# A change to a kernel

A Trainium2 kernel in Tile for eight cores. Each change is traced through the code before it is run; then its result is given, and at the end why.

## The inputs

From the reference program:

~~~python
kernel_name = 'mk_conv_preact_d1_conv_nhwc768_8fdda3'
_drawn_inputs = setup_float32
def setup_float32(seed: int = 0):
    np.random.seed(seed)
    _w = jnp.asarray
    def _rec_inputs():
        import jax
        import jax.numpy as jnp
        _gk = jax.random.key(0)
        x = 7.572e-06 + 1 * jax.random.normal(jax.random.fold_in(_gk, 1), (64, 14, 14, 768), jnp.float32)
        return x
    x = _rec_inputs()
    def _L0_conv_setup():
        import jax, jax.numpy as jnp
        import numpy as np
        B, H, W = (64, 14, 14)
        DIM, NH, LORA = (768, 12, 4)
        HD = DIM // NH
        key = jax.random.key(0)
        ks = jax.random.split(key, 12)
        s = 0.02
        return {'x': jax.random.normal(ks[0], (B, H, W, DIM), dtype=jnp.float32), 'qkv_w': jax.random.normal(ks[1], (3 * DIM, DIM), dtype=jnp.float32) * s, 'qkv_b': jax.random.normal(ks[2], (3 * DIM,), dtype=jnp.float32) * s, 'proj_w': jax.random.normal(ks[3], (DIM, DIM), dtype=jnp.float32) * s, 'proj_b': jax.random.normal(ks[4], (DIM,), dtype=jnp.float32) * s, 'la_q': jax.random.normal(ks[5], (LORA, DIM), dtype=jnp.float32) * s, 'lb_q': jax.random.normal(ks[6], (DIM, LORA), dtype=jnp.float32) * s, 'la_v': jax.random.normal(ks[7], (LORA, DIM), dtype=jnp.float32) * s, 'lb_v': jax.random.normal(ks[8], (DIM, LORA), dtype=jnp.float32) * s, 'rel_pos_h': jax.random.normal(ks[9], (2 * H - 1, HD), dtype=jnp.float32) * s, 'rel_pos_w': jax.random.normal(ks[10], (2 * W - 1, HD), dtype=jnp.float32) * s}
    _L0_conv_all = _L0_conv_setup()
    _L0_conv_in = {k: v for k, v in _L0_conv_all.items() if k in ('qkv_w', 'qkv_b', 'proj_w', 'proj_b', 'la_q', 'lb_q', 'la_v', 'lb_v', 'rel_pos_h', 'rel_pos_w', )}
    del _L0_conv_all
    return {
        "x": x,
        "L0_conv_qkv_w": _L0_conv_in["qkv_w"],
        "L0_conv_qkv_b": _L0_conv_in["qkv_b"],
        "L0_conv_proj_w": _L0_conv_in["proj_w"],
        "L0_conv_proj_b": _L0_conv_in["proj_b"],
        "L0_conv_la_q": _L0_conv_in["la_q"],
        "L0_conv_lb_q": _L0_conv_in["lb_q"],
        "L0_conv_la_v": _L0_conv_in["la_v"],
        "L0_conv_lb_v": _L0_conv_in["lb_v"],
        "L0_conv_rel_pos_h": _L0_conv_in["rel_pos_h"],
        "L0_conv_rel_pos_w": _L0_conv_in["rel_pos_w"],
    }
def setup_float32(seed=0):
    import zlib
    import numpy as np
    out = dict(_drawn_inputs(seed))
    spreads = {}
    factors = {'L0_conv_qkv_b': 5.121,
     'L0_conv_proj_b': 2.778,
     'L0_conv_la_q': 8.0,
     'L0_conv_lb_q': 8.0,
     'L0_conv_la_v': 8.0,
     'L0_conv_lb_v': 8.0,
     'L0_conv_rel_pos_h': 8.0,
     'L0_conv_rel_pos_w': 8.0}
    for name, (base, spread) in spreads.items():
        noise = np.random.default_rng([zlib.crc32(name.encode()), seed]).standard_normal(out[name].shape)
        drawn = base * np.exp(spread * noise) if base else spread * noise
        out[name] = jnp.asarray(drawn.astype(out[name].dtype))
    for name, factor in factors.items():
        out[name] = (out[name] * factor).astype(out[name].dtype)
    return out
def setup_inputs():
    return {k: jnp.asarray(v).astype(jnp.bfloat16) for k, v in setup_float32(0).items()}
~~~

## The kernel

This version passes the check below.

~~~python
import numpy as np
import concourse.bass as bass
import concourse.tile as tile
from concourse import mybir
from concourse.replica_groups import get_cc_xor_peer_info
BF = mybir.dt.bfloat16
F32 = mybir.dt.float32
ALU = mybir.AluOpType
ACTF = mybir.ActivationFunctionType
P = 128
D = 768
NC = 6
NH = 12
HD = 64
T = 196
NI = 8
NT = NI * T
G = 2
GT = G * T
NJ = 13
N_CORES = 8
EPS = 1e-5
def input_shard_spec():
    return {"x": (("core_a", "core_b", "hbm"), None, None, None)}
def rows_of(j):
    return min(P, NT - j * P)
def kernel(tc, ins, outs):
    nc = tc.nc
    x = ins["x"]
    out = outs[0]
    xf = x[:, :, :, :].rearrange("b h w c -> (b h w) c")
    of = out[:, :, :, :].rearrange("b h w c -> (b h w) c")
    ident_np = np.eye(P, dtype=np.float32)
    gm = np.zeros((P, NC, 32), np.float32)
    gt = np.zeros((32, NC, P), np.float32)
    for c in range(NC):
        for p in range(P):
            g = (c * P + p) // 24
            gm[p, c, g] = 1.0 / 48.0
            gt[g, c, p] = 1.0
    oh = np.zeros((64, T), np.float32)
    for k in range(T):
        oh[k // 14, k] = 1.0
        oh[14 + k % 14, k] = 1.0
    rev = np.zeros((P, 27), np.float32)
    for r in range(27):
        rev[r, 26 - r] = 1.0
    d_ident = nc.inline_tensor(ident_np, name="c_ident")
    d_gm = nc.inline_tensor(gm.reshape(P, NC * 32), name="c_gm")
    d_gt = nc.inline_tensor(gt.reshape(32, NC * P), name="c_gt")
    d_oh = nc.inline_tensor(np.concatenate([oh, oh], 0), name="c_oh")
    d_rev = nc.inline_tensor(rev, name="c_rev")
    land = nc.dram_tensor("land", [N_CORES - 1, NT, D], BF)
    with (
        tc.tile_pool(name="const", bufs=1) as const,
        tc.tile_pool(name="big", bufs=1) as big,
        tc.tile_pool(name="work", bufs=2) as work,
        tc.tile_pool(name="raw", bufs=4) as raw,
        tc.tile_pool(name="ps_st", bufs=2, space=bass.MemoryType.PSUM) as ps_st,
        tc.tile_pool(name="ps_mm", bufs=2, space=bass.MemoryType.PSUM) as ps_mm,
        tc.tile_pool(name="ps_po", bufs=2, space=bass.MemoryType.PSUM) as ps_po,
    ):
        def mm(name="mm"):
            return ps_mm.tile([P, 512], F32, tag="mm", name=name)
        xs = big.tile([P, NJ, D], BF, name="xs")
        wq = ins["L0_conv_qkv_w"]
        wp = ins["L0_conv_proj_w"]
        ident_f = const.tile([P, P], F32, name="ident_f")
        nc.gpsimd.dma_start(out=ident_f[:], in_=d_ident[:, :])
        def load_x(eng, j0, j1):
            if j1 == NJ:
                n = rows_of(NJ - 1)
                eng.dma_start(out=xs[:n, NJ - 1, :], in_=xf[(NJ - 1) * P :, :])
                j1 -= 1
            if j1 > j0:
                eng.dma_start(out=xs[:, j0:j1, :], in_=xf[j0 * P : j1 * P, :].rearrange("(j p) c -> p j c", p=P))
        def load_w(eng, src, o):
            t = raw.tile([P, 3, D], BF, tag="wraw", name="wraw")
            eng.dma_start(out=t[:], in_=src[o * 384 : (o + 1) * 384, :].rearrange("(k p) c -> p k c", p=P))
            return t
        load_x(nc.sync, 0, 2)
        load_x(nc.scalar, 2, 4)
        wtiles = [None] * 6
        lb = const.tile([P, 2, NC, 4], BF, name="lb")
        la = const.tile([P, 2, D], BF, name="la")
        relp = const.tile([P, 2, 2, HD], BF, name="relp")
        bqkv = const.tile([P, 18], BF, name="bqkv")
        oh_f = const.tile([P, T], F32, name="oh_f")
        rev_f = const.tile([P, 27], F32, name="rev_f")
        gm_s = const.tile([P, NC, 32], F32, name="gm_s")
        gt_s = const.tile([32, NC, P], F32, name="gt_s")
        nc.vector.memset(la[:], 0.0)
        nc.vector.memset(relp[:], 0.0)
        wtiles[0] = load_w(nc.sync, wq, 0)
        nc.gpsimd.dma_start(out=lb[:, 0], in_=ins["L0_conv_lb_q"][:, :].rearrange("(c p) r -> p c r", p=P))
        nc.gpsimd.dma_start(out=la[:4, 0, :], in_=ins["L0_conv_la_q"][:, :])
        nc.gpsimd.dma_start(out=gm_s[:], in_=d_gm[:, :].rearrange("p (c g) -> p c g", c=NC))
        nc.gpsimd.dma_start(out=gt_s[:], in_=d_gt[:, :].rearrange("g (c p) -> g c p", c=NC))
        wtiles[1] = load_w(nc.scalar, wq, 1)
        wtiles[2] = load_w(nc.sync, wq, 2)
        wtiles[3] = load_w(nc.scalar, wq, 3)
        nc.gpsimd.dma_start(out=bqkv[:], in_=ins["L0_conv_qkv_b"][:].rearrange("(o p) -> p o", p=P))
        nc.gpsimd.dma_start(out=oh_f[:], in_=d_oh[:, :])
        nc.gpsimd.dma_start(out=rev_f[:], in_=d_rev[:, :])
        for d in range(2):
            nc.gpsimd.dma_start(out=relp[:27, 0, d], in_=ins["L0_conv_rel_pos_h"][:, :])
            nc.gpsimd.dma_start(out=relp[:27, 1, d], in_=ins["L0_conv_rel_pos_w"][:, :])
        nc.gpsimd.dma_start(out=lb[:, 1], in_=ins["L0_conv_lb_v"][:, :].rearrange("(c p) r -> p c r", p=P))
        nc.gpsimd.dma_start(out=la[:4, 1, :], in_=ins["L0_conv_la_v"][:, :])
        wtiles[4] = load_w(nc.sync, wq, 4)
        wtiles[5] = load_w(nc.sync, wq, 5)
        load_x(nc.sync, 4, 7)
        load_x(nc.sync, 7, 10)
        load_x(nc.sync, 10, NJ)
        ptiles = [load_w(nc.sync, wp, 0), load_w(nc.sync, wp, 1)]
        bias_bc = const.tile([P, D], F32, name="bias_bc")
        pb_row = const.tile([P, D], BF, name="pb_row")
        nc.gpsimd.dma_start(out=pb_row[:], in_=ins["L0_conv_proj_b"][:].rearrange("(a c) -> a c", a=1).broadcast_to([P, D]))
        ident = const.tile([P, P], BF, name="ident")
        nc.vector.tensor_copy(ident[:], ident_f[:])
        rev_b = const.tile([P, 27], BF, name="rev_b")
        nc.vector.tensor_copy(rev_b[:], rev_f[:])
        bias_f = const.tile([P, 18], F32, name="bias_f")
        nc.vector.tensor_copy(bias_f[:, 0:6], bqkv[:, 0:6])
        nc.vector.tensor_scalar(bias_f[:, 6:12], bqkv[:, 6:12], 0.125, None, ALU.mult)
        mhalf = const.tile([32, G], F32, name="mhalf")
        nc.vector.memset(mhalf[:], -0.5)
        Ka = [big.tile([P, NC, 2, GT], BF, name=f"Ka{b}") for b in range(2)]
        Va = [big.tile([98, G, 2, NH, 65], BF, name=f"Va{b}") for b in range(2)]
        for b in range(2):
            for lo, e in ((64, 0), (0, 1)):
                nc.gpsimd.tensor_copy(
                    Ka[b][lo : lo + 64, :, e, :].rearrange("p c (g t) -> p c g t", g=G),
                    oh_f[lo : lo + 64, None, None, :].broadcast_to([64, NC, G, T]),
                )
            nc.gpsimd.memset(Va[b][:, :, :, :, 64:65], 1.0)
        xT = big.tile([P, NC, NT], BF, name="xT")
        def transpose_x(j):
            n = rows_of(j)
            ps = ps_mm.tile([P, NC, P], BF, tag="mm", name="xt_ps")
            for c in range(NC):
                nc.tensor.transpose(ps[:, c, :n], xs[:n, j, c * P : (c + 1) * P], ident[:n, :n])
            nc.scalar.copy(xT[:, :, j * P : j * P + n], ps[:, :, :n])
        def group_norm(g):
            st = work.tile([P, NC, G, 6], F32, name="gn_st")
            for i in range(G):
                for c in range(NC):
                    t0 = (g * G + i) * T
                    nc.vector.bn_stats(out=st[:, c, i, :], in_=xT[:, c, t0 : t0 + T])
            s6 = st[:].rearrange("p c i (h s) -> p (c i) h s", h=2)
            ex = work.tile([P, NC * G, 2, 2], F32, name="gn_ex")
            nc.vector.tensor_copy(ex[:, :, :, 0], s6[:, :, :, 1])
            sq = work.tile([P, NC * G, 2], F32, name="gn_sq")
            nc.vector.tensor_tensor(sq[:], s6[:, :, :, 1], s6[:, :, :, 1], ALU.mult)
            nc.vector.scalar_tensor_tensor(ex[:, :, :, 1], s6[:, :, :, 2], 1.0 / 98.0, sq[:], ALU.mult, ALU.add)
            gp = mm("gn_ps")
            for c in range(NC):
                nc.tensor.matmul(gp[:32, : G * 4], gm_s[:, c, :], ex[:, c * G : (c + 1) * G].rearrange("p i h s -> p (i h s)"),
                                 start=(c == 0), stop=(c == NC - 1))
            gs = work.tile([32, G, 2, 2], F32, name="gn_gs")
            nc.vector.tensor_copy(gs[:].rearrange("p i h s -> p (i h s)"), gp[:32, : G * 4])
            ms = work.tile([32, G, 2], F32, name="gn_ms")
            nc.vector.tensor_tensor(ms[:], gs[:, :, 0, :], gs[:, :, 1, :], ALU.add)
            v = work.tile([32, G], F32, name="gn_v")
            nc.vector.tensor_tensor(v[:], ms[:, :, 0], ms[:, :, 0], ALU.mult)
            nc.vector.tensor_tensor(v[:], ms[:, :, 1], v[:], ALU.subtract)
            ab = work.tile([32, G, 2], F32, name="gn_ab")
            nc.vector.tensor_scalar(v[:], v[:], EPS, None, ALU.add)
            nc.gpsimd.tensor_tensor(ab[:, :, 0], v[:], mhalf[:], ALU.pow)
            nc.vector.scalar_tensor_tensor(ab[:, :, 1], ms[:, :, 0], -1.0, ab[:, :, 0], ALU.mult, ALU.mult)
            bp = mm("gn_bp")
            for c in range(NC):
                nc.tensor.matmul(bp[:, c * G * 2 : (c + 1) * G * 2], gt_s[:, c, :], ab[:].rearrange("p i s -> p (i s)"),
                                 start=True, stop=True)
            sb = work.tile([P, NC, G, 2], F32, name="gn_sb")
            nc.vector.tensor_copy(sb[:].rearrange("p c i s -> p (c i s)"), bp[:, : NC * G * 2])
            for i in range(G):
                for c in range(NC):
                    t0 = (g * G + i) * T
                    nc.vector.tensor_scalar(xT[:, c, t0 : t0 + T], xT[:, c, t0 : t0 + T],
                                            sb[:, c, i, 0:1], sb[:, c, i, 1:2], ALU.mult, ALU.add)
        wT = big.tile([P, NC, 3 * D], BF, name="wT")
        wpT = big.tile([P, NC, D], BF, name="wpT")
        lbT = const.tile([P, 2, D], BF, name="lbT")
        nc.vector.memset(lbT[:], 0.0)
        for j in range(4):
            transpose_x(j)
        for a in range(2):
            for h in range(2):
                ps = ps_mm.tile([P, 3, P], BF, tag="mm", name="lb_ps")
                for c in range(3):
                    nc.tensor.transpose(ps[:4, c, :], lb[:, a, h * 3 + c, :], ident[:])
                nc.vector.tensor_copy(lbT[:4, a, h * 384 : (h + 1) * 384], ps[:4].rearrange("r c p -> r (c p)"))
        flip = [0]
        def evac(dst, src, scale=None):
            flip[0] ^= 1
            if flip[0]:
                if scale is None:
                    nc.scalar.copy(dst, src)
                else:
                    nc.scalar.mul(dst, src, scale)
            else:
                if scale is None:
                    nc.vector.tensor_copy(dst, src)
                else:
                    nc.vector.tensor_scalar(dst, src, scale, None, ALU.mult)
        def prep_w(tiles, dst, base, lora, scale):
            for c in range(NC):
                ps = mm("w_ps")
                if lora is not None:
                    a, o0 = lora
                    nc.tensor.matmul(ps[:, :384], la[:, a, c * P : (c + 1) * P], lbT[:, a, o0 : o0 + 384], start=True, stop=False)
                for k in range(3):
                    nc.tensor.matmul(ps[:, k * P : (k + 1) * P], tiles[:, k, c * P : (c + 1) * P], ident[:],
                                     start=(lora is None and k == 0), stop=(k == 2))
                evac(dst[:, c, base : base + 384], ps[:, :384], scale)
        for h in range(2):
            prep_w(wtiles[h], wT, h * 384, (0, h * 384), None)
        for h in range(2):
            prep_w(wtiles[2 + h], wT, D + h * 384, None, 0.125)
        relT = const.tile([P, 2, 27], BF, name="relT")
        for a in range(2):
            ps = mm("rel_ps")
            nc.tensor.matmul(ps[:, :27], relp[:, a].rearrange("p d c -> p (d c)"), rev_b[:], start=True, stop=True)
            nc.vector.tensor_copy(relT[:, a, :], ps[:, :27])
        rst = const.tile([P, 2, 14, P], BF, name="rst")
        nc.gpsimd.memset(rst[:], 0.0)
        for a in range(2):
            for u in range(14):
                s = 13 - u
                nc.gpsimd.tensor_copy(rst[64:128, a, u, a * 14 : a * 14 + 14], relT[64:128, a, s : s + 14])
                nc.gpsimd.tensor_copy(rst[0:64, a, u, 64 + a * 14 : 64 + a * 14 + 14], relT[0:64, a, s : s + 14])
        for h in range(2):
            prep_w(wtiles[4 + h], wT, 2 * D + h * 384, (1, h * 384), None)
        aoT = big.tile([P, NC, NT], BF, name="aoT")
        def qkv(g, Qa):
            b = g % 2
            xn = xT[:, :, g * GT : (g + 1) * GT]
            for oc in range(12):
                ps = mm("qk_ps")
                for c in range(NC):
                    nc.tensor.matmul(ps[:, :GT], wT[:, c, oc * P : (oc + 1) * P], xn[:, c, :], start=(c == 0), stop=(c == NC - 1))
                cc = oc % 6
                if oc < 6:
                    nc.scalar.activation(Qa[:, cc, 0, :], ps[:, :GT], ACTF.Identity, bias=bias_f[:, oc : oc + 1])
                    nc.vector.tensor_copy(Qa[64:128, cc, 1, :], Qa[64:128, cc, 0, :])
                else:
                    nc.vector.tensor_scalar(Ka[b][0:64, cc, 0, :], ps[0:64, :GT], bias_f[0:64, oc : oc + 1], None, ALU.add)
                    nc.vector.tensor_scalar(Ka[b][64:128, cc, 1, :], ps[64:128, :GT], bias_f[64:128, oc : oc + 1], None, ALU.add)
            for i in range(G):
                for k in range(2):
                    t0 = i * T + k * 98
                    for n in range(2):
                        ps = mm("v_ps")
                        for c in range(NC):
                            nc.tensor.matmul(ps[:98, :384], xn[:, c, t0 : t0 + 98], wT[:, c, 2 * D + n * 384 : 2 * D + (n + 1) * 384],
                                             start=(c == 0), stop=(c == NC - 1))
                        nc.scalar.copy(Va[b][:, i, k, n * 6 : (n + 1) * 6, 0:64], ps[:98, :384].rearrange("p (h d) -> p h d", h=6))
        def rel(g, Qa):
            for cc in range(NC):
                ps = mm("rl_ps")
                o4 = ps[:, :GT].rearrange("p (i h w) -> p i h w", i=G, h=14)
                r4 = Qa[:, cc, 0, :].rearrange("p (i h w) -> p i h w", i=G, h=14)
                for a in range(2):
                    for u in range(14):
                        o = o4[:, :, u, :] if a == 0 else o4[:, :, :, u]
                        r = r4[:, :, u, :] if a == 0 else r4[:, :, :, u]
                        nc.tensor.matmul(o, rst[:, a, u, :], r, start=(a == 0 and u == 0), stop=(a == 1 and u == 13),
                                         skip_group_check=True)
                nc.scalar.copy(Qa[64:128, cc, 0, :], ps[64:128, :GT])
                nc.vector.tensor_copy(Qa[0:64, cc, 1, :], ps[0:64, :GT])
        def attention(g, i, Qa):
            b = g % 2
            t0 = i * T
            tg = (g * G + i) * T
            ao = work.tile([P, 2, D], BF, name="ao")
            for half in range(2):
                po = [ps_po.tile([P, 512], F32, tag="po", name="po") for _ in range(2)]
                for pc in range(3):
                    cc = half * 3 + pc
                    st = ps_st.tile([P, 2, 512], F32, tag="st", name="st")
                    for e in range(2):
                        for k in range(2):
                            nc.tensor.matmul(st[:98, e, k * T : (k + 1) * T], Ka[b][:, cc, e, t0 + k * 98 : t0 + (k + 1) * 98],
                                             Qa[:, cc, e, t0 : t0 + T], start=True, stop=True)
                    pt = work.tile([98, 2, 2, T], BF, name="pt", bufs=3)
                    nc.scalar.activation(pt[:].rearrange("p e k t -> p e (k t)"), st[:98, :, : 2 * T], ACTF.Exp)
                    for qc, (q0, qn) in enumerate(((0, 128), (128, 68))):
                        for e in range(2):
                            hh = pc * 2 + e
                            for k in range(2):
                                nc.tensor.matmul(po[qc][:qn, hh * 65 : (hh + 1) * 65], pt[:, e, k, q0 : q0 + qn],
                                                 Va[b][:, i, k, cc * 2 + e, :], start=(k == 0), stop=(k == 1))
                for qc, (q0, qn) in enumerate(((0, 128), (128, 68))):
                    pv = po[qc][:qn, :390].rearrange("p (h d) -> p h d", h=6)
                    rc = work.tile([P, 6, 1], F32, name="rc", bufs=4)
                    nc.vector.reciprocal(rc[:qn], pv[:, :, 64:65])
                    nc.vector.tensor_tensor(ao[:qn, qc, half * 384 : (half + 1) * 384].rearrange("p (h d) -> p h d", h=6),
                                            pv[:, :, 0:64], rc[:qn].broadcast_to([qn, 6, 64]), ALU.mult)
                ps = ps_mm.tile([P, 3, T], BF, tag="mm", name="at_ps")
                for f in range(3):
                    for qc, (q0, qn) in enumerate(((0, 128), (128, 68))):
                        nc.tensor.transpose(ps[:, f, q0 : q0 + qn], ao[:qn, qc, half * 384 + f * P : half * 384 + (f + 1) * P], ident[:qn, :qn])
                nc.vector.tensor_copy(aoT[:, half * 3 : (half + 1) * 3, tg : tg + T], ps[:])
        def project(j):
            n = rows_of(j)
            for h in range(2):
                ps = mm("pr_ps")
                for f in range(NC):
                    nc.tensor.matmul(ps[:n, :384], aoT[:, f, j * P : j * P + n], wpT[:, f, h * 384 : (h + 1) * 384],
                                     start=(f == 0), stop=(f == NC - 1))
                nc.vector.tensor_tensor(xs[:n, j, h * 384 : (h + 1) * 384], ps[:n, :384], xs[:n, j, h * 384 : (h + 1) * 384], ALU.add)
        def bias_setup():
            for h in range(2):
                prep_w(ptiles[h], wpT, h * 384, None, None)
            for h in range(2):
                ps = mm("b_ps")
                for f in range(NC):
                    nc.tensor.matmul(ps[:, :384], bqkv[:, 12 + f : 13 + f].broadcast_to([P, P]), wpT[:, f, h * 384 : (h + 1) * 384],
                                     start=(f == 0), stop=(f == NC - 1))
                nc.vector.tensor_tensor(bias_bc[:, h * 384 : (h + 1) * 384], ps[:, :384], pb_row[:, h * 384 : (h + 1) * 384], ALU.add)
        def add_bias(j):
            n = rows_of(j)
            nc.gpsimd.tensor_tensor(xs[:n, j, :], xs[:n, j, :], bias_bc[:n, :], ALU.add)
        def new_q():
            return big.tile([P, NC, 2, GT], BF, name="Qa", tag="Qa", bufs=2)
        NG = NI // G
        group_norm(0)
        Qs = [new_q()]
        qkv(0, Qs[0])
        rel(0, Qs[0])
        for j in range(4, NJ):
            transpose_x(j)
        for g in range(1, NG):
            group_norm(g)
        bias_setup()
        for j in range(NJ):
            add_bias(j)
        done_j = 0
        for g in range(NG):
            for i in range(G):
                attention(g, i, Qs[g])
                while (done_j + 1) * P <= (g * G + i + 1) * T or (g == NG - 1 and i == G - 1 and done_j < NJ):
                    project(done_j)
                    done_j += 1
                if i == 0 and g + 1 < NG:
                    Qs.append(new_q())
                    qkv(g + 1, Qs[g + 1])
                    rel(g + 1, Qs[g + 1])
        eng = [mybir.EngineType.Pool, mybir.EngineType.SP]
        with tc.collective(replica_groups=[list(range(N_CORES))], shared_outs=[land[:, :, :]], sems=NJ) as cc_:
            for arm in tc.SwitchCoreId(eng, n=512):
                r = arm.logical % N_CORES
                if r:
                    peer = get_cc_xor_peer_info(arm.logical, r, node_id_4=arm.node_id_4)
                    for j in range(NJ):
                        n = rows_of(j)
                        cc_.remote_dma(land[r - 1, j * P : j * P + n, :], xs[:n, j, :], remote_sem=cc_.sems[j],
                                       pid=peer.peer_pid, routing_id=peer.peer_routing_id, dma_engine_mask=peer.peer_dma_mask)
                    cc_.wait_entry_barrier(synchronizes=[])
                else:
                    cc_.wait_entry_barrier(synchronizes=[])
                    inc = sum(get_cc_xor_peer_info(arm.logical + q, q, node_id_4=arm.node_id_4).peer_dma_mask.bit_count() for q in range(1, N_CORES))
                    for j in range(NJ):
                        n = rows_of(j)
                        nc.sync.dma_start(out=of[j * P : j * P + n, :], in_=xs[:n, j, :])
                        cc_.wait_inc(cc_.sems[j], inc, acquire=[land[:, j * P : j * P + n, :]])
                        nc.sync.dma_start(out=of[NT:, :].rearrange("(r t) c -> r t c", t=NT)[:, j * P : j * P + n, :],
                                          in_=land[:, j * P : j * P + n, :])
~~~

## The check

Each version is built for the chip and then run in the instruction-level simulator with its race detector on. The run must end, and the outputs must be finite and agree with the reference within bounds. A version can fail by a data race, a semaphore race, a deadlock, NaN or inf, wrong values, a read of memory that it has not written, or a refusal by the build. The simulator fills memory that was never written with NaN and refuses most reads of bytes that still belong to an earlier tile. Tile gives a tile its slot at its first write; tiles of one tag take their slots in the order in which the code first writes them, while other ready work may be reordered; a deadlock over slots is found when the kernel is built.

## Change 1, to the kernel above

~~~diff
--- before.py
+++ after.py
@@ -1,3 +1,4 @@
+import ml_dtypes
 import numpy as np
 import concourse.bass as bass
 import concourse.tile as tile
@@ -21,7 +22,7 @@
 N_CORES = 8
 EPS = 1e-5
 def input_shard_spec():
-    return {"x": (("core_a", "core_b", "hbm"), None, None, None)}
+    return {}
 def rows_of(j):
     return min(P, NT - j * P)
 def kernel(tc, ins, outs):
@@ -45,11 +46,12 @@
     rev = np.zeros((P, 27), np.float32)
     for r in range(27):
         rev[r, 26 - r] = 1.0
-    d_ident = nc.inline_tensor(ident_np, name="c_ident")
+    bf = ml_dtypes.bfloat16
+    d_ident = nc.inline_tensor(ident_np.astype(bf), name="c_ident")
     d_gm = nc.inline_tensor(gm.reshape(P, NC * 32), name="c_gm")
     d_gt = nc.inline_tensor(gt.reshape(32, NC * P), name="c_gt")
-    d_oh = nc.inline_tensor(np.concatenate([oh, oh], 0), name="c_oh")
-    d_rev = nc.inline_tensor(rev, name="c_rev")
+    d_oh = nc.inline_tensor(np.concatenate([oh, oh], 0).astype(bf), name="c_oh")
+    d_rev = nc.inline_tensor(rev.astype(bf), name="c_rev")
     land = nc.dram_tensor("land", [N_CORES - 1, NT, D], BF)
     with (
         tc.tile_pool(name="const", bufs=1) as const,
@@ -65,33 +67,35 @@
         xs = big.tile([P, NJ, D], BF, name="xs")
         wq = ins["L0_conv_qkv_w"]
         wp = ins["L0_conv_proj_w"]
-        ident_f = const.tile([P, P], F32, name="ident_f")
-        nc.gpsimd.dma_start(out=ident_f[:], in_=d_ident[:, :])
+        ident = const.tile([P, P], BF, name="ident")
+        nc.sync.dma_start(out=ident[:], in_=d_ident[:, :])
         def load_x(eng, j0, j1):
             if j1 == NJ:
                 n = rows_of(NJ - 1)
-                eng.dma_start(out=xs[:n, NJ - 1, :], in_=xf[(NJ - 1) * P :, :])
+                eng.dma_start(out=xs[:n, NJ - 1, :], in_=xf[bass.ds(pid * NT + (NJ - 1) * P, n), :])
                 j1 -= 1
             if j1 > j0:
-                eng.dma_start(out=xs[:, j0:j1, :], in_=xf[j0 * P : j1 * P, :].rearrange("(j p) c -> p j c", p=P))
+                eng.dma_start(out=xs[:, j0:j1, :],
+                              in_=xf[bass.ds(pid * NT + j0 * P, (j1 - j0) * P), :].rearrange("(j p) c -> p j c", p=P))
         def load_w(eng, src, o):
             t = raw.tile([P, 3, D], BF, tag="wraw", name="wraw")
             eng.dma_start(out=t[:], in_=src[o * 384 : (o + 1) * 384, :].rearrange("(k p) c -> p k c", p=P))
             return t
-        load_x(nc.sync, 0, 2)
-        load_x(nc.scalar, 2, 4)
         wtiles = [None] * 6
         lb = const.tile([P, 2, NC, 4], BF, name="lb")
         la = const.tile([P, 2, D], BF, name="la")
         relp = const.tile([P, 2, 2, HD], BF, name="relp")
         bqkv = const.tile([P, 18], BF, name="bqkv")
-        oh_f = const.tile([P, T], F32, name="oh_f")
-        rev_f = const.tile([P, 27], F32, name="rev_f")
+        oh_f = const.tile([P, T], BF, name="oh_f")
+        rev_b = const.tile([P, 27], BF, name="rev_b")
         gm_s = const.tile([P, NC, 32], F32, name="gm_s")
         gt_s = const.tile([32, NC, P], F32, name="gt_s")
         nc.vector.memset(la[:], 0.0)
         nc.vector.memset(relp[:], 0.0)
-        wtiles[0] = load_w(nc.sync, wq, 0)
+        wtiles[0] = load_w(nc.scalar, wq, 0)
+        pid = nc.sync.partition_id()
+        load_x(nc.sync, 0, 2)
+        load_x(nc.sync, 2, 4)
         nc.gpsimd.dma_start(out=lb[:, 0], in_=ins["L0_conv_lb_q"][:, :].rearrange("(c p) r -> p c r", p=P))
         nc.gpsimd.dma_start(out=la[:4, 0, :], in_=ins["L0_conv_la_q"][:, :])
         nc.gpsimd.dma_start(out=gm_s[:], in_=d_gm[:, :].rearrange("p (c g) -> p c g", c=NC))
@@ -101,7 +105,7 @@
         wtiles[3] = load_w(nc.scalar, wq, 3)
         nc.gpsimd.dma_start(out=bqkv[:], in_=ins["L0_conv_qkv_b"][:].rearrange("(o p) -> p o", p=P))
         nc.gpsimd.dma_start(out=oh_f[:], in_=d_oh[:, :])
-        nc.gpsimd.dma_start(out=rev_f[:], in_=d_rev[:, :])
+        nc.gpsimd.dma_start(out=rev_b[:], in_=d_rev[:, :])
         for d in range(2):
             nc.gpsimd.dma_start(out=relp[:27, 0, d], in_=ins["L0_conv_rel_pos_h"][:, :])
             nc.gpsimd.dma_start(out=relp[:27, 1, d], in_=ins["L0_conv_rel_pos_w"][:, :])
@@ -116,14 +120,10 @@
         bias_bc = const.tile([P, D], F32, name="bias_bc")
         pb_row = const.tile([P, D], BF, name="pb_row")
         nc.gpsimd.dma_start(out=pb_row[:], in_=ins["L0_conv_proj_b"][:].rearrange("(a c) -> a c", a=1).broadcast_to([P, D]))
-        ident = const.tile([P, P], BF, name="ident")
-        nc.vector.tensor_copy(ident[:], ident_f[:])
-        rev_b = const.tile([P, 27], BF, name="rev_b")
-        nc.vector.tensor_copy(rev_b[:], rev_f[:])
         bias_f = const.tile([P, 18], F32, name="bias_f")
         nc.vector.tensor_copy(bias_f[:, 0:6], bqkv[:, 0:6])
         nc.vector.tensor_scalar(bias_f[:, 6:12], bqkv[:, 6:12], 0.125, None, ALU.mult)
-        mhalf = const.tile([32, G], F32, name="mhalf")
+        mhalf = const.tile([32, NI], F32, name="mhalf")
         nc.vector.memset(mhalf[:], -0.5)
         Ka = [big.tile([P, NC, 2, GT], BF, name=f"Ka{b}") for b in range(2)]
         Va = [big.tile([98, G, 2, NH, 65], BF, name=f"Va{b}") for b in range(2)]
@@ -141,44 +141,44 @@
             for c in range(NC):
                 nc.tensor.transpose(ps[:, c, :n], xs[:n, j, c * P : (c + 1) * P], ident[:n, :n])
             nc.scalar.copy(xT[:, :, j * P : j * P + n], ps[:, :, :n])
-        def group_norm(g):
-            st = work.tile([P, NC, G, 6], F32, name="gn_st")
-            for i in range(G):
+        def group_norm(i0, n, eng):
+            st = const.tile([P, NC, n, 6], F32, name=f"gn_st{i0}")
+            for i in range(n):
                 for c in range(NC):
-                    t0 = (g * G + i) * T
+                    t0 = (i0 + i) * T
                     nc.vector.bn_stats(out=st[:, c, i, :], in_=xT[:, c, t0 : t0 + T])
             s6 = st[:].rearrange("p c i (h s) -> p (c i) h s", h=2)
-            ex = work.tile([P, NC * G, 2, 2], F32, name="gn_ex")
+            ex = const.tile([P, NC * n, 2, 2], F32, name=f"gn_ex{i0}")
             nc.vector.tensor_copy(ex[:, :, :, 0], s6[:, :, :, 1])
-            sq = work.tile([P, NC * G, 2], F32, name="gn_sq")
+            sq = const.tile([P, NC * n, 2], F32, name=f"gn_sq{i0}")
             nc.vector.tensor_tensor(sq[:], s6[:, :, :, 1], s6[:, :, :, 1], ALU.mult)
             nc.vector.scalar_tensor_tensor(ex[:, :, :, 1], s6[:, :, :, 2], 1.0 / 98.0, sq[:], ALU.mult, ALU.add)
             gp = mm("gn_ps")
             for c in range(NC):
-                nc.tensor.matmul(gp[:32, : G * 4], gm_s[:, c, :], ex[:, c * G : (c + 1) * G].rearrange("p i h s -> p (i h s)"),
+                nc.tensor.matmul(gp[:32, : n * 4], gm_s[:, c, :], ex[:, c * n : (c + 1) * n].rearrange("p i h s -> p (i h s)"),
                                  start=(c == 0), stop=(c == NC - 1))
-            gs = work.tile([32, G, 2, 2], F32, name="gn_gs")
-            nc.vector.tensor_copy(gs[:].rearrange("p i h s -> p (i h s)"), gp[:32, : G * 4])
-            ms = work.tile([32, G, 2], F32, name="gn_ms")
+            gs = const.tile([32, n, 2, 2], F32, name=f"gn_gs{i0}")
+            nc.vector.tensor_copy(gs[:].rearrange("p i h s -> p (i h s)"), gp[:32, : n * 4])
+            ms = const.tile([32, n, 2], F32, name=f"gn_ms{i0}")
             nc.vector.tensor_tensor(ms[:], gs[:, :, 0, :], gs[:, :, 1, :], ALU.add)
-            v = work.tile([32, G], F32, name="gn_v")
+            v = const.tile([32, n], F32, name=f"gn_v{i0}")
             nc.vector.tensor_tensor(v[:], ms[:, :, 0], ms[:, :, 0], ALU.mult)
             nc.vector.tensor_tensor(v[:], ms[:, :, 1], v[:], ALU.subtract)
-            ab = work.tile([32, G, 2], F32, name="gn_ab")
+            ab = const.tile([32, n, 2], F32, name=f"gn_ab{i0}")
             nc.vector.tensor_scalar(v[:], v[:], EPS, None, ALU.add)
-            nc.gpsimd.tensor_tensor(ab[:, :, 0], v[:], mhalf[:], ALU.pow)
+            nc.gpsimd.tensor_tensor(ab[:, :, 0], v[:], mhalf[:, :n], ALU.pow)
             nc.vector.scalar_tensor_tensor(ab[:, :, 1], ms[:, :, 0], -1.0, ab[:, :, 0], ALU.mult, ALU.mult)
             bp = mm("gn_bp")
             for c in range(NC):
-                nc.tensor.matmul(bp[:, c * G * 2 : (c + 1) * G * 2], gt_s[:, c, :], ab[:].rearrange("p i s -> p (i s)"),
+                nc.tensor.matmul(bp[:, c * n * 2 : (c + 1) * n * 2], gt_s[:, c, :], ab[:].rearrange("p i s -> p (i s)"),
                                  start=True, stop=True)
-            sb = work.tile([P, NC, G, 2], F32, name="gn_sb")
-            nc.vector.tensor_copy(sb[:].rearrange("p c i s -> p (c i s)"), bp[:, : NC * G * 2])
-            for i in range(G):
+            sb = const.tile([P, NC, n, 2], F32, name=f"gn_sb{i0}")
+            nc.vector.tensor_copy(sb[:].rearrange("p c i s -> p (c i s)"), bp[:, : NC * n * 2])
+            for i in range(n):
                 for c in range(NC):
-                    t0 = (g * G + i) * T
-                    nc.vector.tensor_scalar(xT[:, c, t0 : t0 + T], xT[:, c, t0 : t0 + T],
-                                            sb[:, c, i, 0:1], sb[:, c, i, 1:2], ALU.mult, ALU.add)
+                    t0 = (i0 + i) * T
+                    eng(i).tensor_scalar(xT[:, c, t0 : t0 + T], xT[:, c, t0 : t0 + T],
+                                         sb[:, c, i, 0:1], sb[:, c, i, 1:2], ALU.mult, ALU.add)
         wT = big.tile([P, NC, 3 * D], BF, name="wT")
         wpT = big.tile([P, NC, D], BF, name="wpT")
         lbT = const.tile([P, 2, D], BF, name="lbT")
@@ -205,15 +205,17 @@
                 else:
                     nc.vector.tensor_scalar(dst, src, scale, None, ALU.mult)
         def prep_w(tiles, dst, base, lora, scale):
-            for c in range(NC):
-                ps = mm("w_ps")
-                if lora is not None:
-                    a, o0 = lora
-                    nc.tensor.matmul(ps[:, :384], la[:, a, c * P : (c + 1) * P], lbT[:, a, o0 : o0 + 384], start=True, stop=False)
-                for k in range(3):
-                    nc.tensor.matmul(ps[:, k * P : (k + 1) * P], tiles[:, k, c * P : (c + 1) * P], ident[:],
-                                     start=(lora is None and k == 0), stop=(k == 2))
-                evac(dst[:, c, base : base + 384], ps[:, :384], scale)
+            for c2 in range(NC // 2):
+                ps = ps_st.tile([P, 2, 512], F32, tag="st", name="w_ps")
+                for d in range(2):
+                    c = c2 * 2 + d
+                    if lora is not None:
+                        a, o0 = lora
+                        nc.tensor.matmul(ps[:, d, :384], la[:, a, c * P : (c + 1) * P], lbT[:, a, o0 : o0 + 384], start=True, stop=False)
+                    for k in range(3):
+                        nc.tensor.matmul(ps[:, d, k * P : (k + 1) * P], tiles[:, k, c * P : (c + 1) * P], ident[:],
+                                         start=(lora is None and k == 0), stop=(k == 2))
+                evac(dst[:, c2 * 2 : c2 * 2 + 2, base : base + 384], ps[:, :, :384], scale)
         for h in range(2):
             prep_w(wtiles[h], wT, h * 384, (0, h * 384), None)
         for h in range(2):
@@ -257,18 +259,18 @@
                                              start=(c == 0), stop=(c == NC - 1))
                         nc.scalar.copy(Va[b][:, i, k, n * 6 : (n + 1) * 6, 0:64], ps[:98, :384].rearrange("p (h d) -> p h d", h=6))
         def rel(g, Qa):
-            for cc in range(NC):
-                ps = mm("rl_ps")
-                o4 = ps[:, :GT].rearrange("p (i h w) -> p i h w", i=G, h=14)
-                r4 = Qa[:, cc, 0, :].rearrange("p (i h w) -> p i h w", i=G, h=14)
+            for cp in range(NC // 2):
+                ps = ps_mm.tile([P, 2, GT], BF, tag="mm", name="rl_ps")
+                o4 = ps[:].rearrange("p c (i h w) -> p (c i) h w", i=G, h=14)
+                r4 = Qa[:, 2 * cp : 2 * cp + 2, 0, :].rearrange("p c (i h w) -> p c i h w", i=G, h=14)
                 for a in range(2):
                     for u in range(14):
                         o = o4[:, :, u, :] if a == 0 else o4[:, :, :, u]
-                        r = r4[:, :, u, :] if a == 0 else r4[:, :, :, u]
+                        r = r4[:, :, :, u, :] if a == 0 else r4[:, :, :, :, u]
                         nc.tensor.matmul(o, rst[:, a, u, :], r, start=(a == 0 and u == 0), stop=(a == 1 and u == 13),
                                          skip_group_check=True)
-                nc.scalar.copy(Qa[64:128, cc, 0, :], ps[64:128, :GT])
-                nc.vector.tensor_copy(Qa[0:64, cc, 1, :], ps[0:64, :GT])
+                nc.scalar.copy(Qa[64:128, 2 * cp : 2 * cp + 2, 0, :], ps[64:128])
+                nc.vector.tensor_copy(Qa[0:64, 2 * cp : 2 * cp + 2, 1, :], ps[0:64])
         def attention(g, i, Qa):
             b = g % 2
             t0 = i * T
@@ -325,14 +327,13 @@
         def new_q():
             return big.tile([P, NC, 2, GT], BF, name="Qa", tag="Qa", bufs=2)
         NG = NI // G
-        group_norm(0)
+        group_norm(0, G, lambda i: nc.vector)
         Qs = [new_q()]
         qkv(0, Qs[0])
         rel(0, Qs[0])
         for j in range(4, NJ):
             transpose_x(j)
-        for g in range(1, NG):
-            group_norm(g)
+        group_norm(G, NI - G, lambda i: nc.vector if i < 3 else nc.gpsimd)
         bias_setup()
         for j in range(NJ):
             add_bias(j)
~~~

### Trace

1. The hunks in order.
- The import adds `ml_dtypes`. `input_shard_spec` returns `{}`, so `x` arrives whole.
- `d_ident`, `d_oh` and `d_rev` become bf16 constants in DRAM.
- `ident` is loaded directly by `nc.sync`. `load_x` indexes `xf` by `bass.ds(pid * NT + ...)`.
- `oh_f` turns BF and `rev_b` replaces `rev_f`. `wtiles[0]` moves to `nc.scalar`. `pid = nc.sync.partition_id()` is new, and x tiles 2..3 move to sync.
- The two cast copies go, and `mhalf` widens to `[32, NI]`.
- `group_norm(i0, n, eng)` puts its temporaries in `const` under names carrying `i0`, with widths in `n`. The final apply goes through `eng(i)`.
- `prep_w` takes pairs of c in a `ps_st` tile with tag "st".
- `rel` takes pairs of cc in a `[P, 2, GT]` BF tile with tag "mm".
- The calls become `group_norm(0, G, ...)` and `group_norm(G, NI - G, ...)`.

2. Constants. Does each bf16 DMA keep its dtype? `nc.sync.dma_start(out=ident[:], in_=d_ident[:, :])` is bf16 to bf16, so it is no cast and sync may issue it. `oh_f` and `rev_b` are also bf16 to bf16. The values are 0 and 1, exact in bf16. The gpsimd `tensor_copy` from `oh_f` into `Ka` now reads bf16 and writes bf16. The only reader of `rev_b` is the `rel_ps` matmul, and its writer `nc.gpsimd.dma_start(out=rev_b[:], ...)` is traced earlier. `rev_f` and `ident_f` have no remaining reader. This closes.

3. Dynamic x loads. Is `pid` bound when `load_x` runs? `pid = nc.sync.partition_id()` stands just before `load_x(nc.sync, 0, 2)`, and the closure looks the name up at call time. All five calls name `nc.sync`, the engine that holds the value.
The first trip reads rows pid*1568 .. +256, viewed as `(j p) c` with j=2. The call (4,7) reads 384 rows from pid*1568+512. The last call, (10,13), first reads n = 1568-1536 = 32 rows at pid*1568+1536, then j 10..11. For pid=7 the last row is 7*1568+1567 = 12543, and x has 64*196 = 12544 rows. The bounds hold.

4. Which shard does a core take? The tail sends from `arm.logical` with r = logical % 8 into `land[r - 1]`, and core 0 writes that block at rows NT*r. If `partition_id` equals that logical number, block r holds shard r. The printed lines do not show how `partition_id` is computed, so equality stays likely but unproved.

5. group_norm sizes. For n=2 the layout matches the old one. For n=6: `st` [P,6,6,6], `ex` [P,36,2,2], and the slice `ex[:, c*6:(c+1)*6]` gives 24 columns, matching `gp[:32, :24]`. `bp` uses 6*12 = 72 columns, under 512. `mhalf[:, :n]` with n=6 lies within 8 columns, all set by the memset. The names differ between i0=0 and i0=2, so no const slot is reused.
The images cover 0..1, then 2..7. The last t0 is 7*196 = 1372, and +196 = 1568 = NT.

6. The GpSimd apply. `eng(i)` for i = 3..5 gives `nc.gpsimd.tensor_scalar` on `xT` and `sb`. Both are SBUF tiles, so the rule that GpSimd has no PSUM access is untouched. `sb` is written by VectorE from `bp`, and Tile orders that write before the read. It closes.

7. Space. Const temporaries per partition for n=6 are 864+576+288+96+48+24+48+288 = 2232 bytes, and 744 for n=2. The removed work tiles were 2*744 = 1488. `ident_f` (512), half of `oh_f` (392) and `rev_f` (108) also go. The growth is under 1 KiB before padding, so no sum of the whole is needed.

8. prep_w in `ps_st`. The tile `[P, 2, 512]` F32 is 4096 bytes, two banks. `ps[:, d, :384]` stays in bank d. With lora the first matmul starts bank d and the three identity matmuls add to it. Without lora, k=0 starts it, clearing the bank's bits, and k=1,2 overwrite where bits are clear. Each d has its own bank, so the second start does not disturb the first.
PSUM total: st 2*2, mm 2, po 2 = 8 banks, as before. `evac` moves [P,2,384] into `dst[:, c2*2 : c2*2+2, base : base+384]`, so the shapes agree. The last trip, c2=2, covers c=4,5. ScalarE and VectorE both read PSUM legally. The raw tiles still rotate over four slots: `wtiles[4]` takes the slot that `wtiles[0]` frees after its `prep_w`, and nothing in that `prep_w` waits on `wtiles[4]`. It closes.

9. rel, shapes. GT = 392. `ps` is [P,2,392] in BF, 1568 bytes, one bank. `o4` is [P,4,14,14], and for a=0,u=0 `o` is [P,4,14]. `r4` is [P,2,2,14,14], and `r` is [P,2,2,14]. Both have 56 elements per partition, in matching order (c,i,w). For a=1,u=13 `o` is `o4[:, :, :, 13]`, [P,4,14], and `r` is [P,2,2,14]. The counts agree and the ranks differ. Whether the builder compares ranks is not printed.

10. rel, element type. May the matmul write this tile? The old tile came from `mm("rl_ps")`, which is F32. The new line is `ps = ps_mm.tile([P, 2, GT], BF, tag="mm", name="rl_ps")`, and the writer is `nc.tensor.matmul(o, rst[:, a, u, :], r, start=(a == 0 and u == 0), stop=(a == 1 and u == 13), ...)`, not a transpose. The Trainium skill, page "PSUM — Partial Sum Buffer", states that on this chip TensorE writes fp32 to PSUM, and only transposes write the input dtype uncast.
The other BF PSUM tiles, `xt_ps`, `lb_ps` and `at_ps`, are all written by `nc.tensor.transpose`. The exception does not reach `rl_ps`.

11. Is it also an accumulation? The first trip, a=0,u=0, has start true and touches only row u=0 of each image. The 13 later a=0 matmuls fill the other rows with start false. The 14 matmuls of a=1 then write columns `o4[:, :, :, u]`, all of them already written, so each element is a sum of two products. That sum would be held in a bf16 output, with `stop` only at the 28th matmul. `skip_group_check=True` names the group check and does not change the output dtype. So a bf16 destination meets the output-dtype rule. The first call, `rel(0, Qs[0])`, is unconditional.

12. Would values survive if the build let it through? The two reads `nc.scalar.copy(Qa[64:128, 2 * cp : 2 * cp + 2, 0, :], ps[64:128])` and the vector twin have [64,2,392] on both sides. The products go into a bf16 `Qa` anyway, so rounding the partial sum would add little error. The trouble is legality, not accuracy.

13. The tail is untouched: `xs` rows are sent, `land` is acquired and `of` is written. `add_bias` and `project` keep their order on `xs` through Tile.

14. Weighing. The shard numbering of step 4 and the rank difference of step 9 are possible but unproved. The bf16 matmul destination of step 10 lies on every path and is met while the kernel is built, before any value or race can count. The forecast is a refusal by the build at the first matmul of `rel`, over a bf16 PSUM output that accumulates.

Verdict before the run: the build refuses it (chance of passing: 8 in 100).

### Result

The version was refused by the build.

~~~text
AssertionError: matmul output must be fp32 out.dtype=bfloat16
~~~

## Trying a fix

Step 10 found it: the asserted `out` is `rl_ps`, a BF tile written by `nc.tensor.matmul`. In F32, `[P, 2, GT]` needs 3136 bytes, past a 2048-byte bank. So the pair needs two banks and one accumulation group in each, as the "st" tile of `prep_w` gives.

~~~diff
--- before.py
+++ after.py
@@ -261,15 +261,16 @@
         def rel(g, Qa):
             for cp in range(NC // 2):
-                ps = ps_mm.tile([P, 2, GT], BF, tag="mm", name="rl_ps")
-                o4 = ps[:].rearrange("p c (i h w) -> p (c i) h w", i=G, h=14)
-                r4 = Qa[:, 2 * cp : 2 * cp + 2, 0, :].rearrange("p c (i h w) -> p c i h w", i=G, h=14)
-                for a in range(2):
-                    for u in range(14):
-                        o = o4[:, :, u, :] if a == 0 else o4[:, :, :, u]
-                        r = r4[:, :, :, u, :] if a == 0 else r4[:, :, :, :, u]
-                        nc.tensor.matmul(o, rst[:, a, u, :], r, start=(a == 0 and u == 0), stop=(a == 1 and u == 13),
-                                         skip_group_check=True)
-                nc.scalar.copy(Qa[64:128, 2 * cp : 2 * cp + 2, 0, :], ps[64:128])
-                nc.vector.tensor_copy(Qa[0:64, 2 * cp : 2 * cp + 2, 1, :], ps[0:64])
+                ps = ps_st.tile([P, 2, 512], F32, tag="st", name="rl_ps")
+                for d in range(2):
+                    o4 = ps[:, d, :GT].rearrange("p (i h w) -> p i h w", i=G, h=14)
+                    r4 = Qa[:, 2 * cp + d, 0, :].rearrange("p (i h w) -> p i h w", i=G, h=14)
+                    for a in range(2):
+                        for u in range(14):
+                            o = o4[:, :, u, :] if a == 0 else o4[:, :, :, u]
+                            r = r4[:, :, u, :] if a == 0 else r4[:, :, :, u]
+                            nc.tensor.matmul(o, rst[:, a, u, :], r, start=(a == 0 and u == 0), stop=(a == 1 and u == 13),
+                                             skip_group_check=True)
+                nc.scalar.copy(Qa[64:128, 2 * cp : 2 * cp + 2, 0, :], ps[64:128, :, :GT])
+                nc.vector.tensor_copy(Qa[0:64, 2 * cp : 2 * cp + 2, 1, :], ps[0:64, :, :GT])
         def attention(g, i, Qa):
             b = g % 2
~~~

Each group of 28 matmuls now writes F32 inside its own bank, so the assertion is met and no start flag touches the other group. The paired copies remain. The "st" tag keeps its two slots of two banks, so PSUM stays at eight. Its tiles are consumed before a third is needed, so no slot deadlock appears. The remaining risk is what the refusal hid: the dynamic `xf` slices and the numbering of `pid`. A pass is likely. Chance of passing: 82 in 100.

The patched version passed the check.

The pass confirms that F32 tiles with one group of 28 matmuls per bank meet the assertion, and that the dynamic `xf` loads and `pid` agree with the reference in this check; nothing was run on a chip. The patch cures the fault and keeps the paired copies. It gives up one matmul for both `cc`, so a pair takes 56 again, as before the change, and `rel` now shares the "st" slots with `attention`.

## Why change 1 failed

The deciding rule is that a matmul on trn2 writes fp32 to PSUM, while a transpose writes its input dtype. The builder's assertion gives the first half, and the Trainium skill's page "PSUM — Partial Sum Buffer" gives both. Before the change `rel` took its tile from `mm("rl_ps")`, which is always F32, and its 392 columns filled 1568 bytes of one bank.

On a chip. The build refuses this version, so no program exists and nothing reaches a chip.

The trace in hindsight. The forecast was right, and by the real cause; steps 10 and 11 hold. The sums recount: step 7's 2232 and 744 bytes, step 9's 1568 bytes and 56 elements, step 11's 28 matmuls, and step 3's five sync loads.

Step 4's doubt over `partition_id` is settled for the check: the patched version keeps the dynamic x loads and its outputs agree with the reference. Step 9's rank doubt stays open, because the patched `o` and `r` have equal ranks. Step 12's small error was not tested: the message names the output dtype alone, and no version with a bf16 sum was run.

To carry over. When a PSUM tile is narrowed to bf16 so that more columns fit in one bank, check which instruction writes it: a transpose of bf16 data may, but a matmul on trn2 must write fp32, so where its fp32 columns need more than one 2048-byte bank, the work has to be split over banks or smaller tiles.
